# A change to a kernel

A Trainium2 kernel in raw Bass. Each change is traced through the code before it is run; then its result is given, and at the end why.

## The inputs

From the reference program:

~~~python
kernel_name = 'mk_gnn_ffn_d4_gnn_r32_24a8f5'
~~~

The reference program's inputs, by name, type and shape:

~~~text
x: float32 [3125, 256]
src: int32 [50000]
dst: int32 [50000]
edge_attr_64: float32 [50000, 64]
L0_gnn_W_fc: float32 [256, 256]
L0_gnn_W_e: float32 [64, 256]
L0_gnn_attn_h: float32 [8, 32]
L0_gnn_attn_e: float32 [8, 32]
L0_gnn_attn_t: float32 [8, 32]
L0_gnn_bias: float32 [8, 32]
L0_ffn_Wr: float32 [256, 8]
L0_ffn_br: float32 [8]
L0_ffn_W1: float32 [8, 256, 256]
L0_ffn_b1: float32 [8, 256]
L0_ffn_g1: float32 [8, 256]
L0_ffn_be1: float32 [8, 256]
L0_ffn_m1: float32 [8, 256]
L0_ffn_v1: float32 [8, 256]
L0_ffn_W2: float32 [8, 256, 256]
L0_ffn_b2: float32 [8, 256]
L0_ffn_g2: float32 [8, 256]
L0_ffn_be2: float32 [8, 256]
L0_ffn_m2: float32 [8, 256]
L0_ffn_v2: float32 [8, 256]
L0_ffn_Wo: float32 [8, 256, 256]
L0_ffn_bo: float32 [8, 256]
L1_gnn_Wq: float32 [256, 256]
L1_gnn_bq: float32 [256]
L1_gnn_Wk: float32 [256, 256]
L1_gnn_bk: float32 [256]
L1_gnn_Wv: float32 [256, 256]
L1_gnn_bv: float32 [256]
L1_gnn_Ws: float32 [256, 256]
L1_gnn_bs: float32 [256]
L1_gnn_Wl: float32 [3, 256, 256]
L1_gnn_bl: float32 [3, 256]
L1_gnn_Wr: float32 [3, 256, 256]
L1_gnn_gamma: float32 [3, 256]
L1_gnn_beta: float32 [3, 256]
L1_gnn_alpha_res: float32 []
L1_ffn_Wg: float32 [256, 8]
L1_ffn_bg: float32 [8]
L1_ffn_bias: float32 [8]
L1_ffn_W1: float32 [8, 256, 512]
L1_ffn_b1: float32 [8, 512]
L1_ffn_W2: float32 [8, 512, 256]
L1_ffn_b2: float32 [8, 256]
L2_gnn_W: float32 [256, 256]
L2_gnn_att_src: float32 [4, 64]
L2_gnn_att_dst: float32 [4, 64]
L2_gnn_bias: float32 [256]
L2_ffn_router_w: float32 [8, 256]
L2_ffn_w1: float32 [8, 256, 256]
L2_ffn_b1: float32 [8, 256]
L2_ffn_w2: float32 [8, 256, 256]
L2_ffn_b2: float32 [8, 256]
L3_gnn_W_in: float32 [256, 256]
L3_gnn_b_in: float32 [256]
L3_gnn_W_u0: float32 [320, 256]
L3_gnn_b_u0: float32 [256]
L3_gnn_W_u1: float32 [320, 256]
L3_gnn_b_u1: float32 [256]
L3_gnn_W_ro: float32 [256, 256]
L3_gnn_b_ro: float32 [256]
L3_ffn_W_fx: float32 [256, 512]
L3_ffn_b_fx: float32 [512]
L3_ffn_W_x: float32 [256, 512]
L3_ffn_b_x: float32 [512]
L3_ffn_W_slice: float32 [64, 64]
L3_ffn_b_slice: float32 [64]
L3_ffn_W_q: float32 [64, 64]
L3_ffn_W_k: float32 [64, 64]
L3_ffn_W_v: float32 [64, 64]
L3_ffn_W_out: float32 [512, 256]
L3_ffn_b_out: float32 [256]
L3_ffn_temperature: float32 [1, 8, 1, 1]
~~~

## The kernel

This version passes the check below. Parts that the changes do not touch are left out, as marked.

~~~python
from contextlib import ExitStack
import numpy as np
import concourse.bass as bass
from concourse import mybir
ALU = mybir.AluOpType
ACT = mybir.ActivationFunctionType
F32 = mybir.dt.float32
BF16 = mybir.dt.bfloat16
I32 = mybir.dt.int32
U32 = mybir.dt.uint32
AX_X = mybir.AxisListType.X
ds = bass.ds
P = 128
N = 3125
NT = -(-N // P)
NP_ = NT * P
E = 50000
D = 256
KD = D // P
EA = 64
STEPS = 416
GROUPS = 4
SPG = STEPS // GROUPS
# ... lines 24 to 26 left out
ER, EC = 125, E // 125
BIG = 1.0e30
NE = 8
CH = 5
TOK = CH * P
assert STEPS >= ROWS - 1 + NT - 1 and NT % CH == 0
AC = 272
# ... lines 34 to 40 stand in the diff
GP = Q * P
assert EC % BK == 0 and (NT + 1) * CB + P * BK < 1 << 24
assert ES >= (2 * NP_ + NE * (P - 1)) // P and ES % 3 == 0
assert STEPS % W == 0 and W == 4 * Q
class Order:
    def __init__(self, eng, sem, start=0):
        self.eng, self.sem, self.at = eng, sem, start
    def then(self, ins):
        ins.then_inc(self.sem, 1)
        self.at = self.at + 1
        return ins
    def wait(self):
        self.eng.wait_ge(self.sem, self.at)
    def link(self, ins):
        self.then(ins)
        self.wait()
# ... lines 57 to 61 left out
    def sem(self, name):
        s = self.nc.alloc_semaphore(name + "_" + str(self.nc.next_id()))
        self.sems.append(s)
        return s
    def sb(self, name, shape, dt):
        return self.ctx.enter_context(self.nc.sbuf_tensor(name + "_" + str(self.nc.next_id()), shape, dt))
    def ps(self, name, shape, dt=F32):
        return self.ctx.enter_context(self.nc.psum_tensor(name + "_" + str(self.nc.next_id()), shape, dt))
# ... lines 70 to 76 left out
def edge_steps(nc, g):
    with Phase(nc) as ph:
        sb, ps, sem = ph.sb, ph.ps, ph.sem
# ... lines 80 to 103 left out
        zero_rows = sb("zero_rows", [P, D], F32)
        cnt_ps = ps("cnt_ps", [P, NT + 1])
        loaded, consts, counted, summed, done, own, stored, gown = (
            sem(x) for x in ("loaded", "consts", "counted", "summed", "done", "own", "stored", "gown"))
        with nc.Block() as block:
            @block.sync
            def _(sp):
                sp.dma_start(dst_i[:], g.ins["dst_grid"]).then_inc(loaded, 16)
                sp.wait_ge(done, 1)
                with nc.allow_non_contiguous_dma("step tables of 4-byte elements"):
                    sp.dma_start(g.row_dram.rearrange("(g p) -> p g", g=GROUPS), g.row_b[:]).then_inc(stored, 16)
                    sp.dma_start(g.tile_dram.rearrange("(g p) -> p g", g=GROUPS), tile_i[:]).then_inc(stored, 16)
                sp.wait_ge(stored, 32)
                sp.dma_start(g.row_row[:], g.row_dram.rearrange("(a n) -> a n", a=1)).then_inc(stored, 16)
# ... lines 118 to 126 stand in the diff
                o.then(nc.gpsimd.memset(ones[:], 1.0))
                o.then(nc.gpsimd.memset(g.ident[:], 0.0))
                o.then(nc.gpsimd.memset(g.identb[:], 0.0))
                o.then(nc.gpsimd.iota(kcol[:], [[SPG, GROUPS]], 0, 1, allow_small_or_imprecise_dtypes=True))
                o.then(nc.gpsimd.iota(g.pidx[:], [[1, 1]], 0, 1, allow_small_or_imprecise_dtypes=True))
                o.then(nc.gpsimd.iota(g.lane[:], [[1, P]], 0, 0, allow_small_or_imprecise_dtypes=True))
                o.then(nc.gpsimd.iota(g.slot1[:], [[P, STEPS]], 1, 1, allow_small_or_imprecise_dtypes=True))
                o.then(nc.gpsimd.memset(zero_rows[:], 0.0))
                o.wait()
# ... lines 136 to 139 left out
            def _(dve):
                o = Order(dve, own)
                v = nc.vector
                dve.wait_ge(loaded, 16)
# ... lines 144 to 174 left out
            def _(pe):
                pe.wait_ge(counted, 1)
                nc.tensor.matmul(cnt_ps[:], ones[0:ER, :], cnt[:], start=True, stop=True).then_inc(summed, 1)
def slot_tables(nc, g):
    with Phase(nc) as ph:
        sb, ps, sem = ph.sb, ph.ps, ph.sem
# ... lines 181 to 187 left out
        same = sb("same", [SPG, GROUPS, P], BF16)
# ... lines 189 to 193 left out
        loaded, own, tabbed, turn, taken, sent, sames, fr, loc_out = (sem(x) for x in (
            "loaded", "own", "tabbed", "turn", "taken", "sent", "sames", "fr", "loc_out"))
        outs = [g.src_a, g.dst_a, g.loc_a, g.last_a]
        with nc.Block() as block:
            @block.gpsimd
            def _(pool):
                for q in range(GROUPS):
                    nc.gpsimd.indirect_dma_start(
                        out=ids_i[:, q, :, :].rearrange("p c l -> p (c l)"), out_offset=None, in_=g.ins["ids"],
                        in_offset=bass.IndirectOffsetOnAxis(ap=g.row_b[:, q:q + 1], axis=0)).then_inc(loaded, 16)
# ... lines 204 to 222 left out
            def _(dve):
# ... lines 224 to 227 left out
                dve.wait_ge(loaded, 16 * GROUPS)
                o.link(v.tensor_copy(ids_f[:], ids_i[:]))
                src, dst, nxt = (ids_f[:, :, c, :] for c in range(3))
                for q in range(GROUPS):
                    o.then(v.tensor_scalar(loc[:, q, :], dst[:, q, :], g.node0_b[:, q:q + 1], None, ALU.subtract))
                o.wait()
# ... lines 234 to 253 left out
                v.tensor_tensor(same[:], prev[:], tabs[:, 1, :, :], ALU.is_equal).then_inc(sames, 1)
                dve.wait_ge(sames, 1)
                v.tensor_scalar(cut[:], same[:], BIG, -BIG, ALU.mult, ALU.add).then_inc(sames, 1)
            @block.tensor
            def _(pe):
                pe.wait_ge(tabbed, 1)
                n = 0
                for q in range(GROUPS):
                    for b in range(2):
                        if n >= 2:
                            pe.wait_ge(taken, n - 1)
                        for c in range(2):
                            last = nc.tensor.transpose(turned[:, n % 2, c * P:c * P + SPG], tabs[:, 2 * b + c, q, :],
# ... lines 267 to 281 stand in the diff
                sp.dma_start(dst_i[:], g.ins["dst_grid"]).then_inc(loaded, 16)
                sp.dma_start(src_i[:], g.ins["src_grid"]).then_inc(loaded, 16)
                sp.wait_ge(cleared, 1)
                with nc.allow_non_contiguous_dma("one number a partition"):
                    sp.dma_start(g.head_i[1:ER, :], g.ins["dst_grid"][0:ER - 1, EC - 1:EC]).then_inc(loaded, 16)
                sp.dma_start(g.x[:], tile_rows(g.ins["x_in"])).then_inc(xin, 16)
# ... lines 288 to 311 stand in the diff
                o.then(v.tensor_copy(g.head[:], g.head_i[:]))
                o.then(v.tensor_scalar(lo_i[:], src_i[:], P - 1, None, ALU.bitwise_and))
                o.link(v.tensor_scalar(tile_i[:], dst_i[:], 7, None, ALU.arith_shift_right))
                o.then(v.tensor_copy(lo[:], lo_i[:]))
                o.then(v.tensor_scalar(first[:], dst[:], g.head[0:ER, :], None, ALU.is_equal))
                o.link(v.tensor_copy(tile[:], tile_i[:]))
                o.then(v.scalar_tensor_tensor(row[:], tile[:], -float(P), dst[:], ALU.mult, ALU.add))
                o.link(v.tensor_scalar(part[:], tile[:], -1.0, float(NT), ALU.mult, ALU.add))
                o.link(v.tensor_mul(part[:], part[:], first[:]))
                o.link(v.tensor_add(tile[:], tile[:], part[:]))
                o.then(v.scalar_tensor_tensor(src[:], tile[:], float(CB), src[:], ALU.mult, ALU.add))
                o.link(v.tensor_scalar(part[:], row[:], g.pidx[0:ER, :], None, ALU.subtract))
# ... lines 324 to 340 stand in the diff
    return ap.rearrange("(t p) c -> p t c", p=P)
def load_all(nc, ph, eng, pairs, name):
    s = ph.sem(name)
    for out, in_ in pairs:
        eng.dma_start(out, in_).then_inc(s, 16)
    return s, 16 * len(pairs)
def node_rows(nc, g, srcs, w_drams, cols, bias, sinks, ln=False, xn=None, xt=None, relu_add=None):
    S = len(srcs)
    K = S * KD
    NB = max(1, -(-cols // 512))
    DEPTH = 4 // NB
    by_act = bias is None
    with Phase(nc) as ph:
        sb, ps, sem = ph.sb, ph.ps, ph.sem
# ... lines 355 to 365 left out
        w_in, own, rows_set, var_set, std_set, turned, taken, multiplied, summed, evacuated, stored = (sem(x) for x in (
# ... lines 367 to 499 left out
def loaded(nc, engine, row, at, n, top):
    _, values = nc.values_load_multi_w_load_instructions(
        row[0:1, ds(at, n)], engines=(engine,), min_val=0, max_val=top,
        skip_runtime_bounds_check_because="the step tables are clamped to this range where they are made")
    return values
class Ring:
# ... lines 506 to 508 left out
        self.got = [ph.sem(f"{name}_got{b}") for b in range(Q)]
    def program(self, pool, table, used, at, kept=None):
        for n in range(STEPS // Q):
# ... lines 512 to 515 left out
            for j in range(Q):
                self.nc.gpsimd.indirect_dma_start(
                    out=self.rows[:, (n % Q) * Q + j, :], out_offset=None, in_=table,
                    in_offset=bass.IndirectOffsetOnAxis(ap=self.g.src_a[:, n * Q + j:n * Q + j + 1], axis=0)
                ).then_inc(self.got[n % Q], 16)
def edge_sum(nc, g, table, acc, extra, heads=0):
    X = extra.shape[2] if extra is not None else 0
    C = D + X
    with Phase(nc) as ph:
        sb, ps, sem = ph.sb, ph.ps, ph.sem
        ring = Ring(nc, ph, g, "edge", D)
# ... lines 527 to 531 left out
        zeroed, sel_set, extra_set, msg_set, summed, added, far_set = (sem(x) for x in (
            "zeroed", "sel_set", "extra_set", "msg_set", "summed", "added", "far_set"))
        share = 16 if table is None else 64
        with nc.Block() as block:
# ... lines 536 to 549 left out
            def _(sp):
                for n in range(STEPS // Q if table is None else 0):
                    b = n % Q
                    if n >= Q:
                        sp.wait_ge(msg_set, n - Q + 1)
                    sp.dma_start(ring.rows[:, b * Q:(b + 1) * Q, :].rearrange("p j d -> p (j d)"), g.slot_rows[n]
                                 ).then_inc(ring.got[b], 16)
            @block.vector
            def _(dve):
# ... lines 559 to 575 left out
                def body(i, more):
                    for b in range(Q):
                        if not X:
                            if b + 1 < Q:
                                prepare(i, b + 1)
                            elif more:
                                prepare(i + 1, 0)
                        add(i, b)
# ... lines 584 to 588 left out
                dve.wait_ge(added, STEPS + 8)
                v.tensor_tensor(acc[:, :, 0:C], acc[:, :, 0:C], odd[:], ALU.add).then_inc(zeroed, 1)
            @block.scalar
            def _(act):
                def measure(n):
                    if n >= 2:
                        act.wait_ge(sel_set, n - 1)
# ... lines 596 to 599 left out
                if X:
                    measure(0)
                    for n in range(STEPS // Q):
# ... lines 603 to 607 left out
                        nc.scalar.activation(sel[:, n % 2, :, :], far[:, n % 2, :, :], ACT.Relu, scale=-1.0, bias=1.0).then_inc(sel_set, 1)
            @block.tensor
            def _(pe):
                pe.sem_inc(summed, 8)
                with nc.tensor.Fori(0, LOOPS) as i:
                    for b in range(Q):
                        pe.wait_ge(sel_set, i * Q + b + 1)
# ... lines 615 to 617 left out
                        else:
                            pe.wait_ge(ring.got[b], i * share + share)
                        for j in range(Q):
                            n = b * Q + j
# ... lines 622 to 628 stand in the diff
        sb, ps, sem = ph.sb, ph.ps, ph.sem
        ring = Ring(nc, ph, g, "logit", width)
        locs = sb("locs", [P, Q, GP], BF16)
        sel_t = sb("sel_t", [P, 2, Q, P], F32)
        att = sb("att", [EA, W, P], F32) if attr_w is not None else None
        total = sb("total", [P, 2, Q, H], F32)
        prod = sb("prod", [P, Q, D], F32) if dot_scale else None
        ps_b = ps("ps_b", [P, 2, 2 if C > P else 1, 512])
# ... lines 637 to 643 stand in the diff
            return ps_b[:, b % 2, 0, j * P:j * P + C]
# ... lines 645 to 650 stand in the diff
                with nc.sync.Fori(0, LOOPS) as i:
                    for b in range(Q):
                        sp.wait_ge(sel_set, i * Q + b + 1)
                        sp.dma_start(locs[:, b, :], g.loc_slots[ds(i * (W * P) + b * GP, GP)].partition_broadcast(P)
                                     ).then_inc(locs_in[b], 16)
                        if attr_w is not None:
                            rows = loaded(nc, mybir.EngineType.SP, g.row_row, i * W + b * Q, Q, ROWS - 1)
                            sp.wait_ge(made, i * Q + b + 1)
                            for j in range(Q):
                                sp.dma_start(att[:, b * Q + j, :], g.ins["attr_t"][ds(rows[j], 1), :, :].rearrange("a e l -> (a e) l")
                                             ).then_inc(att_in[b], 16)
            @block.scalar
            def _(act):
                for n in range(STEPS // Q):
                    b = n % Q
# ... lines 666 to 671 stand in the diff
            def _(dve):
# ... lines 673 to 713 stand in the diff
                with nc.tensor.Fori(0, LOOPS) as i:
                    for b in range(Q):
                        tiles = loaded(nc, mybir.EngineType.PE, g.tile_row, i * W + b * Q, Q, NT - 1)
                        pe.wait_ge(sel_set, i * Q + b + 5)
                        pe.wait_ge(read, i * Q + b + 1)
                        if attr_w is not None:
# ... lines 720 to 726 left out
                        ins.then_inc(made, 1)
def segment_max(nc, g, logits, maxima, H):
    C = {8: 16, 4: 32, 1: 104}[H]
    CH_, L = C * H, STEPS // C
    S = L * P
    B4 = -(-L // 4)
    with Phase(nc) as ph:
        sb, ps, sem = ph.sb, ph.ps, ph.sem
# ... lines 735 to 739 left out
        through = sb("through", [CH_, 2], F32)
# ... lines 741 to 747 left out
        cut_in, own, laid, turned, kept, ended, lined, carried, begun, topped, back, taken = (sem(x) for x in (
            "cut_in", "own", "laid", "turned", "kept", "ended", "lined", "carried", "begun", "topped", "back", "taken"))
        with nc.Block() as block:
            @block.sync
            def _(sp):
                for c in range(C):
                    at = g.cut_slots[c * S:c * S + S + 1]
                    sp.dma_start(cut[c * H:(c + 1) * H, :], at.partition_broadcast(H)).then_inc(cut_in, 16)
                sp.wait_ge(cut_in, 16 * C)
# ... lines 757 to 799 left out
            def _(dve):
# ... lines 801 to 814 left out
                flat = lambda a: a.rearrange("a h c -> a (h c)")
# ... lines 816 to 825 left out
def mean_layers(nc, g, h, hr, rdeg, w, rows):
# ... lines 827 to 829 left out
    with Phase(nc) as ph:
        sb, ps, sem = ph.sb, ph.ps, ph.sem
# ... lines 832 to 842 left out
        based, used, summed, sel_set, combined, rectified, turned, taken, made, spread, final = (sem(x) for x in (
# ... lines 844 to 849 left out
            def _(sp):
                for k in range(L * T * CH):
                    t = NT if k // CH % T == 0 else k // CH % T - 1
                    c = k % CH
                    if k >= RC:
                        sp.wait_ge(used, k - RC + 1)
                    of = g.counts[t * CB:(t + 1) * CB, :].rearrange("(p n) a -> p (n a)", p=P)
                    sp.dma_start(blocks[:, k % RC, :, :].rearrange("p q n -> p (q n)"), of[:, c * CH * P:(c + 1) * CH * P]
                                 ).then_inc(blocks_in[k % RC], 16)
            @block.gpsimd
            def _(pool):
                nc.gpsimd.iota(behind[:], [[-P, NT]], 0, 0, allow_small_or_imprecise_dtypes=True).then_inc(based, 1)
# ... lines 862 to 976 left out
def bulk(nc, steps, loads=()):
    with Phase(nc) as ph:
        turn, loaded = ph.sem("turn"), ph.sem("loaded")
        with nc.Block() as block:
            @block.sync
            def _(sp):
                for out, in_ in loads:
                    sp.dma_start(out, in_).then_inc(loaded, 16)
                if loads:
                    sp.wait_ge(loaded, 16 * len(loads))
            @block.vector
            def _(dve):
                if loads:
                    dve.wait_ge(loaded, 16 * len(loads))
                for n, (who, make) in enumerate(steps):
                    if who == "v":
                        if n:
                            dve.wait_ge(turn, n)
                        make(nc.vector).then_inc(turn, 1)
            @block.scalar
            def _(act):
                if loads:
                    act.wait_ge(loaded, 16 * len(loads))
                for n, (who, make) in enumerate(steps):
                    if who == "a":
                        if n:
                            act.wait_ge(turn, n)
                        make(nc.scalar).then_inc(turn, 1)
def turn_weights(nc, g, wts, wts_t):
    with Phase(nc) as ph:
# ... lines 1007 to 1009 left out
        with nc.Block() as block:
            @block.vector
            def _(dve):
                with nc.vector.Fori(0, NT // CH) as i:
                    dve.wait_ge(turned, i)
                    nc.vector.tensor_copy(fixed[:], wts[:, ds(i * CH, CH), :]).then_inc(laid, 1)
            @block.tensor
            def _(pe):
                with nc.tensor.Fori(0, NT // CH) as i:
                    pe.wait_ge(laid, i + 1)
                    pe.wait_ge(taken, i * 2)
                    for j in range(CH):
                        ins = nc.tensor.transpose(ps_w[0:NE, j // 4, (j % 4) * P:(j % 4 + 1) * P], fixed[:, j, :], g.ident[:])
                    ins.then_inc(turned, 1)
            @block.scalar
            def _(act):
                with nc.scalar.Fori(0, NT // CH) as i:
                    act.wait_ge(turned, i + 1)
                    nc.scalar.activation(wts_t[:, ds(i * TOK, 512)], ps_w[0:NE, 0, :], ACT.Copy).then_inc(taken, 1)
                    nc.scalar.activation(wts_t[:, ds(i * TOK + 512, P)], ps_w[0:NE, 1, 0:P], ACT.Copy).then_inc(taken, 1)
def experts(nc, g, xt, hidden, w_last, b_last, wts, wts_t):
# ... lines 1031 to 1040 left out
    at = {k: n for n, k in enumerate(inner)}
# ... lines 1042 to 1044 left out
    with Phase(nc) as ph:
        sb, ps, sem = ph.sb, ph.ps, ph.sem
# ... lines 1047 to 1055 left out
        b_in, made, shaped, made_y, added, stored, wc_in, wt_in, put = (sem(x) for x in (
            "b_in", "made", "shaped", "made_y", "added", "stored", "wc_in", "wt_in", "put"))
        with nc.Block() as block:
            @block.sync
            def _(sp):
                sp.dma_start(b_out[:], b_last).then_inc(b_in, 16)
                for e in range(NE):
                    for l in range(L + 1):
                        wd = hidden[l][0] if l < L else w_last
                        sp.dma_start(ws[l][:, e, :, :], by_partition(wd[e])).then_inc(w_in[e], 16)
                for e in range(NE):
# ... lines 1067 to 1080 stand in the diff
                with nc.tensor.Fori(0, NT // CH) as i:
                    def inner_layer(e, l):
                        if l == 0:
                            pe.wait_ge(w_in[e], 16 * (L + 1))
                        else:
                            pe.wait_ge(shaped, i * NI + done[(e, l - 1)])
                        for m in range(dims[l + 1] // P):
                            for h in range(2):
# ... lines 1089 to 1096 left out
                                ins.then_inc(made, 1)
                    def outer_layer(e):
# ... lines 1099 to 1103 left out
                        for t in range(CH):
                            n = out_at[(e, t)]
                            pe.wait_ge(added, i * NO + max(n - 3, 0))
# ... lines 1107 to 1122 left out
            def _(act):
                with nc.scalar.Fori(0, NT // CH) as i:
                    act.wait_ge(made_y, i * NO)
                    nc.scalar.activation(wtc[:], wts_t[:, ds(i * TOK, TOK)], ACT.Copy).then_inc(wt_in, 1)
# ... lines 1127 to 1135 left out
            def _(dve):
                v = nc.vector
                with nc.vector.Fori(0, NT // CH) as i:
# ... lines 1139 to 1141 left out
                    dve.wait_ge(stored, i)
                    for n, (e, t) in enumerate(outer):
                        dve.wait_ge(made_y, i * NO + n + 1)
                        if e:
                            dve.wait_ge(added, i * NO + out_at[(e - 1, t)] + 1)
                        src = ps_y[:, n % 4, 0:D]
# ... lines 1148 to 1153 left out
                        ins.then_inc(added, 1)
                    dve.wait_ge(added, i * NO + NO)
                    xs = g.x[:, ds(i * CH, CH), :]
                    v.tensor_tensor(xs, xs, y[:], ALU.add).then_inc(stored, 1)
# ... lines 1158 to 1160 left out
def to_dram(nc, pairs):
    with Phase(nc) as ph:
        out = ph.sem("out")
        with nc.Block() as block:
            @block.sync
            def _(sp):
                for to, of in pairs:
                    sp.dma_start(to, of).then_inc(out, 16)
                sp.wait_ge(out, 16 * len(pairs))
def row_bc(ap, parts=P):
    return ap.partition_broadcast(parts)
def gnn0(nc, g):
    with Phase(nc) as ph:
        sb = ph.sb
        logits = sb("logits", [P, STEPS, 8], F32)
        wee = sb("wee", [EA, 8], F32)
        et = sb("et", [P, NT, 8], F32)
        with Phase(nc) as p2:
# ... lines 1179 to 1183 left out
            node_rows(nc, g, [g.x], [(g.ins["L0_gnn_W_fc"], 0, 0)], D, None, [(0, D, ft, g.tab8[:, 0:D])], ln=True)
            bulk(nc, head_dots(ft[:], ath[:], tmp[:], eh[:], 8) + head_dots(ft[:], att[:], tmp[:], et[:], 8) + [
                ("v", lambda v: v.tensor_mul(we[:], we[:], ate[0:EA, :])),
                ("v", lambda v: v.tensor_reduce(wee[:], we[:].rearrange("p (h d) -> p h d", h=8), AX_X, ALU.add))],
# ... lines 1188 to 1194 stand in the diff
            bulk(nc, [("v", lambda v: v.tensor_sub(logits[:], logits[:], maxima[:])),
                      ("a", lambda a: a.activation(logits[:], logits[:], ACT.Exp))])
        acc = sb("acc", [P, NT, AC], F32)
        edge_sum(nc, g, None, acc, logits, heads=8)
# ... lines 1199 to 1219 left out
        sb = ph.sb
# ... lines 1221 to 1241 left out
def top2(nc, g, w, oh, oh2, w0, w1, bias_rows=()):
    with Phase(nc) as ph:
        sb = ph.sb
        iota = sb("iota", [P, NE], F32)
# ... lines 1246 to 1270 left out
def assign_slots(nc, g, oh, oh2, slot, eid):
    with Phase(nc) as ph:
        sb, ps, sem = ph.sb, ph.ps, ph.sem
        before, ones = sb("before", [P, P], F32), sb("ones", [P, P], F32)
# ... lines 1275 to 1278 left out
        place, part = (sb(n, [P, NT, NE], F32) for n in ("place", "part"))
# ... lines 1280 to 1283 left out
        own, chosen, counted = sem("own"), sem("chosen"), sem("counted")
        flat = lambda a: a.rearrange("p a b -> p (a b)")
# ... lines 1286 to 1317 left out
            def _(pe):
                pe.wait_ge(chosen, 1)
                nc.tensor.matmul(ps_c[:, 0:NT * NE], ones[:], picked[:].rearrange("p t e -> p (t e)"), start=True, stop=True)
                nc.tensor.matmul(ps_r[:, 0:NT * NE], before[:], picked[:].rearrange("p t e -> p (t e)"), start=True, stop=True
                                 ).then_inc(counted, 1)
def routed_experts(nc, g, xn, w_first, func, b1, w_last, b_last, slot, eid, w0, w1, skip=False):
    F = w_first.shape[2]
    M = F // P
    R = 3
    with Phase(nc) as ph:
        sb, ps, sem = ph.sb, ph.ps, ph.sem
# ... lines 1329 to 1343 left out
        w_in, placed, turned, taken, made, shaped, made_y, added, mixed = (sem(x) for x in (
# ... lines 1345 to 1348 left out
        with nc.Block() as block:
            @block.gpsimd
            def _(pool):
                for c in range(2):
                    for t in range(NT):
# ... lines 1354 to 1359 stand in the diff
                    if t >= CH:
                        pool.wait_ge(mixed, 2 * (t - CH) + 4)
                    for c in range(2):
                        nc.gpsimd.indirect_dma_start(
                            out=back[:, t % CH, c, :], out_offset=None, in_=g.moe_y,
                            in_offset=bass.IndirectOffsetOnAxis(ap=slot[:, c, t:t + 1], axis=0)).then_inc(found[t % CH], 16)
            @block.sync
            def _(sp):
# ... lines 1368 to 1374 left out
                def load(i, j):
                    sp.dma_start(xs[:, j, :], g.moe_x[ds((i * R + j) * P, P), :]).then_inc(xs_in[j], 16)
                def load_first(j, e):
                    sp.dma_start(wf[:, j, :, :], w_first[ds(e, 1), :, :].rearrange("a (k p) c -> p (a k) c", p=P)).then_inc(wf_in[j], 16)
# ... lines 1379 to 1382 left out
                with nc.sync.Fori(0, ES // R - 1) as i:
                    es = loaded(nc, mybir.EngineType.SP, eid, i * R + R, R, NE - 1)
                    for j in range(R):
                        sp.wait_ge(turned, i * R + j + 1)
# ... lines 1387 to 1400 stand in the diff
                pe.sem_inc(made_y, R)
                def turn(i, j):
                    i, j = at(i, j)
                    pe.wait_ge(xs_in[j], i * 16 + 16)
# ... lines 1405 to 1408 left out
                def first(i, j):
# ... lines 1410 to 1418 left out
                    ins.then_inc(made, 1)
                def last(i, j, e):
                    pe.wait_ge(shaped, i * R + j + 1 + R)
                    pe.wait_ge(added, i * R + j + 1 + (2, 0, 1)[j])
# ... lines 1423 to 1426 left out
                def body(i, more):
                    es = loaded(nc, mybir.EngineType.PE, eid, i * R, R, NE - 1)
                    for j in range(R):
                        if more or j + 2 < R:
                            turn(i, j + 2)
                        if more or j + 1 < R:
                            first(i, j + 1)
                        last(i, j, es[j])
# ... lines 1435 to 1442 left out
            def _(act):
# ... lines 1444 to 1459 left out
                def body(i, more):
                    es = loaded(nc, mybir.EngineType.Activation, eid, i * R, R + 1, NE - 1)
                    for j in range(R):
                        if more or j + 2 < R:
                            take(i, j + 2)
                        if more or j + 1 < R:
                            shape(i, j + 1, es[j + 1])
# ... lines 1467 to 1499 left out
def gnn1(nc, g):
    with Phase(nc) as ph:
        sb = ph.sb
# ... lines 1503 to 1505 left out
        with Phase(nc) as p2:
            logits = p2.sb("logits", [P, STEPS, 1], F32)
# ... lines 1508 to 1557 left out
        sb = ph.sb
# ... lines 1559 to 1570 left out
        sb = ph.sb
# ... lines 1572 to 1586 left out
            logits, shift, loop_e = (p2.sb(n, [P, STEPS, 4], F32) for n in ("logits", "shift", "loop_e"))
# ... lines 1588 to 1602 left out
        own = lambda a: a.rearrange("p t (h d) -> p t h d", h=4)
# ... lines 1604 to 1623 left out
        sb = ph.sb
# ... lines 1625 to 1636 left out
        sb, ps, sem = ph.sb, ph.ps, ph.sem
        ring = Ring(nc, ph, g, "max", D)
        w = sb("w", [EA, D], F32)
        att = sb("att", [EA, W, P], F32)
        same = sb("same", [P, Q, GP], BF16)
# ... lines 1642 to 1649 left out
        stored = [sem(f"stored{b}") for b in range(Q)]
        w_in, zeroed, made, mixed, turned, ran, returned, taken = (sem(x) for x in (
            "w_in", "zeroed", "made", "mixed", "turned", "ran", "returned", "taken"))
        with nc.Block() as block:
            @block.gpsimd
            def _(pool):
                ring.program(pool, table, mixed, lambda n: 2 * n + 4)
# ... lines 1657 to 1700 left out
                def body(i, more):
                    for b in range(Q):
                        if b + 1 < Q:
                            turn(i, b + 1)
                        elif more:
                            turn(i + 1, 0)
                        if b + 2 < Q:
                            edges(i, b + 2)
                        elif more:
                            edges(i + 1, b + 2 - Q)
                        give_back(i, b)
# ... lines 1712 to 1756 left out
                def body(i, more):
                    scan(i, 0)
                    mix(i, 2)
                    scan(i, 1)
                    mix(i, 3)
                    scan(i, 2)
                    if more:
                        mix(i + 1, 0)
                    scan(i, 3)
                    if more:
                        mix(i + 1, 1)
# ... lines 1768 to 1773 left out
        sb, sem = ph.sb, ph.sem
        top = sb("top", [P, NT, D], F32)
        found = [sem(f"found{q}") for q in range(CH)]
        added = sem("added")
        with nc.Block() as block:
            @block.gpsimd
            def _(pool):
                for n in range(NT):
                    nc.gpsimd.indirect_dma_start(
                        out=top[:, n, :], out_offset=None, in_=g.seg_rows,
                        in_offset=bass.IndirectOffsetOnAxis(ap=g.seg_end[:, n:n + 1], axis=0)).then_inc(found[n // CH], 16)
            @block.vector
            def _(dve):
                for q in range(CH):
                    dve.wait_ge(found[q], CH * 16)
                    at = hv[:, q * CH:(q + 1) * CH, :]
                    nc.vector.tensor_tensor(at, at, top[:, q * CH:(q + 1) * CH, :], ALU.add).then_inc(added, 1)
def gnn3(nc, g):
    with Phase(nc) as ph:
        sb = ph.sb
# ... lines 1794 to 1801 left out
    H, G, C = 8, 64, 64
# ... lines 1803 to 1805 left out
        sb = ph.sb
# ... lines 1807 to 1817 left out
    sb = ph.sb
# ... lines 1819 to 1827 left out
        made, zed = p2.sem("made"), p2.sem("zed")
        with nc.Block() as block:
            @block.gpsimd
            def _(pool):
                nc.gpsimd.memset(wsl[:], 0.0).then_inc(zed, 1)
                nc.gpsimd.memset(tok[:], 0.0).then_inc(zed, 1)
                nc.gpsimd.iota(real[:], [[P, NT]], 0, 1, allow_small_or_imprecise_dtypes=True).then_inc(made, 1)
# ... lines 1835 to 1843 left out
        sb, ps, sem = p2.sb, p2.ps, p2.sem
# ... lines 1845 to 1856 left out
        ones, xc_in, mid, midded, lmade, lread, zset, eset, wset, fmade, fset, tmade, ttaken, smade, sread, own = (
            sem(x) for x in ("ones", "xc_in", "mid", "midded", "lmade", "lread", "zset", "eset", "wset", "fmade", "fset",
                             "tmade", "ttaken", "smade", "sread", "own"))
# ... lines 1860 to 1967 left out
    sb, ps, sem = ph.sb, ph.ps, ph.sem
# ... lines 1969 to 1975 left out
    at = sb("at", [G, H, G], F32)
# ... lines 1977 to 1980 left out
    w_in, own, pe_own = sem("w_in"), sem("own"), sem("pe_own")
    flat = lambda a: a.rearrange("p h g -> p (h g)")
    with nc.Block() as block:
        @block.sync
        def _(sp):
            for t, s_ in ((wq[:], g.ins["L3_ffn_W_q"]), (wk[:], g.ins["L3_ffn_W_k"]), (wv[:], g.ins["L3_ffn_W_v"]),
                          (wout[:], g.ins["L3_ffn_W_out"].rearrange("(h c) d -> c h d", c=C))):
                sp.dma_start(t, s_).then_inc(w_in, 16)
            sp.wait_ge(w_in, 64)
# ... lines 1990 to 2026 left out
        def _(act):
            act.wait_ge(own, 12)
            nc.scalar.activation(at[:], at[:], ACT.Exp).then_inc(own, 1)
# ... lines 2030 to 2061 left out
def slices_out(nc, g, ph, wt, mix, M):
    sb, ps, sem = ph.sb, ph.ps, ph.sem
# ... lines 2064 to 2066 left out
    b_in, laid, made, added, biased = (sem(x) for x in ("b_in", "laid", "made", "added", "biased"))
    with nc.Block() as block:
        @block.sync
        def _(sp):
            sp.dma_start(bias[:], row_bc(g.ins["L3_ffn_b_out"])).then_inc(b_in, 16)
            sp.wait_ge(b_in, 16)
        @block.scalar
        def _(act):
            with nc.scalar.Fori(0, NT // CH) as i:
                act.wait_ge(made, i * CH)
                nc.scalar.activation(wc[:], wt[:, :, ds(i * TOK, TOK)], ACT.Copy).then_inc(laid, 1)
        @block.tensor
        def _(pe):
            with nc.tensor.Fori(0, NT // CH) as i:
                pe.wait_ge(laid, i + 1)
                for t in range(CH):
                    pe.wait_ge(added, i * CH + max(t - 3, 0))
                    for m in range(M):
                        ins = nc.tensor.matmul(ps_o[:, t % 4, 0:D], wc[:, m, t * P:(t + 1) * P], mix[:, m, :],
                                               start=m == 0, stop=m == M - 1)
                    ins.then_inc(made, 1)
        @block.vector
        def _(dve):
            v = nc.vector
            dve.wait_ge(b_in, 16)
            v.tensor_tensor(g.x[:], g.x[:], bias[:].unsqueeze(1).broadcast_to([P, NT, D]), ALU.add).then_inc(biased, 1)
            dve.wait_ge(biased, 1)
            with nc.vector.Fori(0, NT // CH) as i:
                for t in range(CH):
                    dve.wait_ge(made, i * CH + t + 1)
                    xs = g.x[:, ds(i * CH + t, 1), :].rearrange("p a d -> p (a d)")
                    v.tensor_tensor(xs, xs, ps_o[:, t % 4, 0:D], ALU.add).then_inc(added, 1)
STAGES = [gnn0, ffn0, gnn1, ffn1, gnn2, ffn2, gnn3, ffn3]
def build(nc, ins, out, first=0, last=8):
# ... lines 2101 to 2104 left out
    with ExitStack() as ctx:
        def sb(name, shape, dt=F32):
            return ctx.enter_context(nc.sbuf_tensor(name, shape, dt))
# ... lines 2108 to 2116 left out
        g.tab8 = dram("tab8", [NP_, D + 8])
        g.tab4 = dram("tab4", [NP_, D + 4])
        g.slot_rows = dram("slot_rows", [STEPS // Q, P, Q * D])
        g.moe_x = dram("moe_x", [ES * P, D])
        g.moe_y = dram("moe_y", [ES * P, D])
# ... lines 2122 to 2128 left out
        g.tile_row = sb("tile_row", [1, STEPS], I32)
        g.row_b = sb("row_b", [SPG, GROUPS], I32)
        g.node0_b = sb("node0_b", [SPG, GROUPS])
        g.src_a = sb("src_a", [P, STEPS], I32)
        g.dst_a = sb("dst_a", [P, STEPS])
        g.loc_a = sb("loc_a", [P, STEPS])
# ... lines 2135 to 2140 stand in the diff
        g.head = sb("head", [P, 1])
        g.zeros = sb("zeros", [P, CN // CH])
# ... lines 2143 to 2149 stand in the diff
def layout(x):
    ap = {}
    src, dst = np.asarray(x["src"]), np.asarray(x["dst"])
    pad = EP - E
    dst_p = np.pad(dst, (0, pad), constant_values=1 << 20)
# ... lines 2155 to 2190 left out
~~~

## The check

Each version is built for the chip and then run in the instruction-level simulator with its race detector on. The run must end, and the outputs must be finite and agree with the reference within bounds. A version can fail by a data race, a semaphore race, a deadlock, NaN or inf, wrong values, a read of memory that it has not written, or a refusal by the build. The simulator fills memory that was never written with NaN and refuses most reads of bytes that still belong to an earlier tile.

## Change 1, to the kernel above

~~~diff
--- before.py
+++ after.py
@@ -34,7 +34,7 @@
 W = 16
 Q = 4
 ES = 57
-BK = 16
+BK = 40
 CN = NT * P
 CB = P * CN
 LOOPS = STEPS // W
@@ -118,9 +118,7 @@
                 sp.dma_start(g.tile_row[:], g.tile_dram.rearrange("(a n) -> a n", a=1)).then_inc(stored, 16)
                 sp.wait_ge(consts, 2)
                 sp.dma_start(g.seg_rows[SLOTS:SLOTS + P, :], zero_rows[:]).then_inc(stored, 16)
-                for n in range(ES):
-                    sp.dma_start(g.moe_x[n * P:(n + 1) * P, :], zero_rows[:]).then_inc(stored, 16)
-                sp.wait_ge(stored, 80 + 16 * ES)
+                sp.wait_ge(stored, 80)
             @block.gpsimd
             def _(pool):
                 o = Order(pool, gown)
@@ -267,15 +265,12 @@
                                                        g.ident[0:SPG, 0:SPG])
                         last.then_inc(turn, 1)
                         n += 1
-def pair_counts(nc, g):
-    NB = EC // BK
+def pair_places(nc, g):
     with Phase(nc) as ph:
         sb, sem = ph.sb, ph.sem
         src_i, dst_i, lo_i, tile_i = (sb(n, [ER, EC], I32) for n in ("src_i", "dst_i", "lo_i", "tile_i"))
         src, dst, lo, tile, row, first, part = (sb(n, [ER, EC], F32) for n in ("src", "dst", "lo", "tile", "row", "first", "part"))
-        at, dump, same, again = (sb(n, [ER, NB, BK], F32) for n in ("at", "dump", "same", "again"))
-        loaded, own, cleared, dumped, zeroed, xin = (sem(x) for x in ("loaded", "own", "cleared", "dumped", "zeroed", "xin"))
-        flat = lambda a: a.rearrange("p b j -> p (b j)")
+        loaded, own, cleared, xin = (sem(x) for x in ("loaded", "own", "cleared", "xin"))
         with nc.Block() as block:
             @block.sync
             def _(sp):
@@ -288,24 +283,13 @@
                 sp.wait_ge(xin, 16)
             @block.gpsimd
             def _(pool):
-                nc.gpsimd.memset(g.zeros[:], 0.0).then_inc(zeroed, 1)
-                nc.gpsimd.iota(flat(dump[:]), [[0, NB], [1, BK]], (NT + 1) * CB, BK, allow_small_or_imprecise_dtypes=True).then_inc(dumped, 1)
-            @block.scalar
-            def _(act):
-                act.wait_ge(zeroed, 1)
-                act.wait_ge(xin, 16)
-                for t in range(NT + 1):
-                    act.dma_start(g.counts[t * CB:(t + 1) * CB, :].rearrange("(p q c) a -> p q (c a)", p=P, q=CH),
-                                  g.zeros[:].unsqueeze(1).broadcast_to([P, CH, CN // CH])).then_inc(g.filled, 16)
-                act.dma_start(g.counts[(NT + 1) * CB:(NT + 1) * CB + P * BK, :].rearrange("(p c) a -> p (c a)", p=P),
-                              g.zeros[:, 0:BK]).then_inc(g.filled, 16)
+                nc.gpsimd.memset(g.zeros[:], 0.0)
             @block.vector
             def _(dve):
                 o = Order(dve, own)
                 v = nc.vector
                 v.memset(g.head_i[:], -1).then_inc(cleared, 1)
                 o.then(v.memset(g.put_n[:], 1.0))
-                o.then(v.memset(again[:], 0.0))
                 dve.wait_ge(loaded, 48)
                 o.then(v.tensor_copy(src[:], src_i[:]))
                 o.then(v.tensor_copy(dst[:], dst_i[:]))
@@ -324,17 +308,7 @@
                 o.then(v.scalar_tensor_tensor(src[:], lo[:], float(CN - 1), src[:], ALU.mult, ALU.add))
                 o.link(v.tensor_mul(part[:], part[:], first[:]))
                 o.link(v.tensor_sub(row[:], row[:], part[:]))
-                o.link(v.tensor_add(flat(at[:]), src[:], row[:]))
-                n = g.put_n[:].rearrange("p (b j) -> p b j", j=BK)
-                for d in range(1, BK):
-                    o.link(v.tensor_tensor(same[:, :, 0:BK - d], at[:, :, d:BK], at[:, :, 0:BK - d], ALU.is_equal))
-                    o.then(v.tensor_tensor(n[:, :, 0:BK - d], n[:, :, 0:BK - d], same[:, :, 0:BK - d], ALU.add))
-                    o.link(v.tensor_tensor(again[:, :, d:BK], again[:, :, d:BK], same[:, :, 0:BK - d], ALU.max))
-                dve.wait_ge(dumped, 1)
-                o.link(v.tensor_sub(dump[:], dump[:], at[:]))
-                o.link(v.tensor_mul(dump[:], dump[:], again[:]))
-                o.link(v.tensor_add(at[:], at[:], dump[:]))
-                o.link(v.tensor_copy(g.put_at[:], flat(at[:])))
+                o.link(v.tensor_add(g.place[:], src[:], row[:]))
 def by_partition(ap):
     return ap.rearrange("(k p) c -> p k c", p=P)
 def tile_rows(ap):
@@ -622,7 +596,7 @@
                             rhs = msg[:, b % 2, j, :] if X else ring.rows[:, n, :]
                             pe.wait_ge(added, i * W + n + 1)
                             nc.tensor.matmul(ps_a[:, n % 8, 0:C], sel[:, b % 2, j, :], rhs, start=True, stop=True).then_inc(summed, 1)
-def edge_logits(nc, g, table, width, node_cols, logits, value0, key0, second=None, attr_w=None, dot_scale=None):
+def edge_logits(nc, g, table, width, node_cols, logits, value0, key0, second=None, attr_w=None, dot_scale=None, pairs=False):
     C = node_cols.shape[2]
     H = logits.shape[2]
     with Phase(nc) as ph:
@@ -637,7 +611,11 @@
         locs_in = [sem(f"locs_in{b}") for b in range(Q)]
         att_in = [sem(f"att_in{b}") for b in range(Q)] if attr_w is not None else None
         kept = [sem(f"kept{b}") for b in range(Q)]
-        sel_set, made, read, own = (sem(x) for x in ("sel_set", "made", "read", "own"))
+        sel_set, made, read, own, merged, dumped = (sem(x) for x in ("sel_set", "made", "read", "own", "merged", "dumped"))
+        NB = EC // BK
+        equal = sb("equal", [ER, 4, EC], F32) if pairs else None
+        later = sb("later", [ER, NB, BK], F32) if pairs else None
+        dump = sb("dump", [ER, EC], F32) if pairs else None
         def product(b, j):
             if C > P:
                 return ps_b[:, b % 2, j // 2, (j % 2) * 256:(j % 2) * 256 + C]
@@ -645,6 +623,9 @@
         with nc.Block() as block:
             @block.gpsimd
             def _(pool):
+                if pairs:
+                    nc.gpsimd.iota(dump[:].rearrange("p (b j) -> p b j", j=BK), [[0, NB], [1, BK]], (NT + 1) * CB, BK,
+                                   allow_small_or_imprecise_dtypes=True).then_inc(dumped, 1)
                 ring.program(pool, table, read, lambda n: n + 3, kept)
             @block.sync
             def _(sp):
@@ -666,6 +647,12 @@
                     act.wait_ge(ring.got[b], (n // Q) * 64 + 64)
                     act.dma_start(g.slot_rows[n].rearrange("p (j d) -> p j d", d=D),
                                   ring.rows[:, b * Q:(b + 1) * Q, value0:value0 + D]).then_inc(kept[b], 16)
+                    if pairs:
+                        for k in range(n * (NT + 1) * CH // (STEPS // Q), (n + 1) * (NT + 1) * CH // (STEPS // Q)):
+                            act.dma_start(g.counts[k * P * CH * P:(k + 1) * P * CH * P, :].rearrange("(p c) a -> p (c a)", p=P),
+                                          g.zeros[:]).then_inc(g.filled, 16)
+                        if n < ES:
+                            act.dma_start(g.moe_x[n * P:(n + 1) * P, :], g.zeros[:, 0:D]).then_inc(g.filled, 16)
                 for b in range(Q):
                     act.wait_ge(kept[b], LOOPS * 16)
             @block.vector
@@ -673,41 +660,71 @@
                 v = nc.vector
                 dve.sem_inc(sel_set, 4)
                 dve.sem_inc(read, 2)
-                def select(i, b):
-                    dve.wait_ge(locs_in[b], i * 16 + 16)
+                o = Order(dve, merged)
+                def select(n):
+                    b = n % Q
+                    dve.wait_ge(locs_in[b], (n // Q) * 16 + 16)
                     v.tensor_scalar(sel_t[:, b % 2, :, :].rearrange("p j e -> p (j e)"), locs[:, b, :],
                                     g.pidx[:], None, ALU.is_equal).then_inc(sel_set, 1)
-                def combine(i, b):
-                    at = logits[:, ds(i * W + b * Q, Q), :]
-                    dve.wait_ge(made, i * Q + b + 5)
-                    dve.wait_ge(ring.got[b], i * 64 + 64)
+                def combine(n):
+                    b = n % Q
+                    at = logits[:, n * Q:n * Q + Q, :]
+                    dve.wait_ge(made, n + 5)
+                    dve.wait_ge(ring.got[b], (n // Q) * 64 + 64)
                     if dot_scale:
                         for j in range(Q):
                             ins = v.tensor_tensor_reduce(prod[:, j, :], ring.rows[:, b * Q + j, key0:key0 + D], product(b, j),
                                                          dot_scale, 0.0, ALU.mult, ALU.add, total[:, b % 2, j, :])
                         ins.then_inc(own, 1)
-                        dve.wait_ge(own, i * Q + b + 1)
+                        dve.wait_ge(own, n + 1)
                         v.tensor_copy(at, total[:, b % 2, :, :]).then_inc(read, 1)
                     else:
                         both = ps_b[:, b % 2, 0, :].rearrange("p (j c) -> p j c", c=P)
                         v.tensor_tensor(total[:, b % 2, :, :], ring.rows[:, b * Q:(b + 1) * Q, key0:key0 + H],
                                         both[:, :, 0:H], ALU.add).then_inc(own, 1)
                         if second is not None:
-                            v.tensor_copy(second[:, ds(i * W + b * Q, Q), :], both[:, :, H:2 * H])
-                        dve.wait_ge(own, i * Q + b + 1)
+                            v.tensor_copy(second[:, n * Q:n * Q + Q, :], both[:, :, H:2 * H])
+                        dve.wait_ge(own, n + 1)
                         v.scalar_tensor_tensor(at, total[:, b % 2, :, :], 0.2, total[:, b % 2, :, :], ALU.mult, ALU.max
                                                ).then_inc(read, 1)
-                def body(i, more):
-                    for b in range(Q):
-                        if b + 1 < Q:
-                            select(i, b + 1)
-                        elif more:
-                            select(i + 1, 0)
-                        combine(i, b)
-                select(0, 0)
-                with nc.vector.Fori(0, LOOPS - 1) as i:
-                    body(i, True)
-                body(LOOPS - 1, False)
+                def compare(d, chain):
+                    dve.wait_ge(merged, o.at - 1)
+                    at = equal[:, 2 * chain + d % 2, :]
+                    o.then(v.tensor_tensor(at[:, d:EC], g.place[:, d:EC], g.place[:, 0:EC - d], ALU.is_equal))
+                def merge(d, chain):
+                    dve.wait_ge(merged, o.at - 1)
+                    o.then(v.tensor_tensor(g.put_n[:, d:EC], g.put_n[:, d:EC], equal[:, 2 * chain + d % 2, d:EC], ALU.add))
+                def mark(d):
+                    dve.wait_ge(merged, o.at - 1)
+                    again = equal[:, d % 2, :].rearrange("p (b j) -> p b j", j=BK)
+                    o.then(v.tensor_tensor(later[:, :, 0:BK - d], later[:, :, 0:BK - d], again[:, :, d:BK], ALU.max))
+                def pair_work(n):
+                    for d in range(2 * n + 1, min(2 * n + 3, EC // 2 + 1)):
+                        compare(d, 0)
+                        if d > 1:
+                            merge(EC - d + 1, 1)
+                        if d < EC // 2:
+                            compare(EC - d, 1)
+                        merge(d, 0)
+                        if d < BK:
+                            mark(d)
+                if pairs:
+                    o.then(v.memset(later[:], 0.0))
+                    o.link(v.memset(equal[:], 0.0))
+                select(0)
+                for n in range(STEPS // Q):
+                    if n + 1 < STEPS // Q:
+                        select(n + 1)
+                    combine(n)
+                    if pairs:
+                        pair_work(n)
+                if pairs:
+                    flat = later[:].rearrange("p b j -> p (b j)")
+                    dve.wait_ge(dumped, 1)
+                    o.link(v.tensor_sub(dump[:], dump[:], g.place[:]))
+                    o.link(v.tensor_mul(dump[:], dump[:], flat))
+                    o.link(v.tensor_add(dump[:], dump[:], g.place[:]))
+                    o.link(v.tensor_copy(g.put_at[:], dump[:]))
             @block.tensor
             def _(pe):
                 pe.sem_inc(made, 4)
@@ -1067,14 +1084,14 @@
                     sp.wait_ge(w_in[e], 16 * (L + 1))
             @block.gpsimd
             def _(pool):
-                pool.wait_ge(g.filled, 16 * (NT + 2))
+                pool.wait_ge(g.filled, 16 * ((NT + 1) * CH + ES))
                 for b in range(EC // BK):
                     if b:
                         pool.wait_ge(put, 16 * BK * b)
                     for j in range(b * BK, (b + 1) * BK):
                         nc.gpsimd.indirect_dma_start(
                             out=g.counts, out_offset=bass.IndirectOffsetOnAxis(ap=g.put_at[:, j:j + 1], axis=0),
-                            in_=g.put_n[:, j:j + 1], in_offset=None, compute_op=ALU.add).then_inc(put, 16)
+                            in_=g.put_n[:, j:j + 1], in_offset=None).then_inc(put, 16)
                 pool.wait_ge(put, 16 * EC)
             @block.tensor
             def _(pe):
@@ -1188,7 +1205,7 @@
                 loads=[(ath[:], row_bc(g.ins["L0_gnn_attn_h"])), (att[:], row_bc(g.ins["L0_gnn_attn_t"])),
                        (ate[:], row_bc(g.ins["L0_gnn_attn_e"])), (we[:], g.ins["L0_gnn_W_e"])])
             to_dram(nc, [(tile_rows(g.tab8[:, D:D + 8]), eh[:])])
-        edge_logits(nc, g, g.tab8, D + 8, et, logits, 0, D, attr_w=wee[:])
+        edge_logits(nc, g, g.tab8, D + 8, et, logits, 0, D, attr_w=wee[:], pairs=True)
         with Phase(nc) as p2:
             maxima = p2.sb("maxima", [P, STEPS, 8], F32)
             segment_max(nc, g, logits, maxima, 8)
@@ -1354,6 +1371,9 @@
                         nc.gpsimd.indirect_dma_start(
                             out=g.moe_x, out_offset=bass.IndirectOffsetOnAxis(ap=slot[:, c, t:t + 1], axis=0),
                             in_=xn[:, t, :], in_offset=None).then_inc(placed, 16)
+                for n in range(ES):
+                    pool.wait_ge(added, n + 1 + R)
+                    pool.dma_start(g.moe_y[n * P:(n + 1) * P, :], y[:, n % R, :]).then_inc(out[n % R], 16)
                 for b in range(R):
                     pool.wait_ge(out[b], 16 * (ES // R))
                 for t in range(NT):
@@ -1387,14 +1407,6 @@
                         load(i + 1, j)
                         sp.wait_ge(made, i * R + j + 1 + R)
                         load_first(j, es[j])
-                        sp.wait_ge(added, i * R + j + 1 + R)
-                        sp.dma_start(g.moe_y[ds((i * R + j) * P, P), :], y[:, j, :]).then_inc(out[j], 16)
-                for j in range(R):
-                    n = ES - R + j
-                    sp.wait_ge(added, n + 1 + R)
-                    sp.dma_start(g.moe_y[n * P:(n + 1) * P, :], y[:, j, :]).then_inc(out[j], 16)
-                for b in range(R):
-                    sp.wait_ge(out[b], 16 * (ES // R))
             @block.tensor
             def _(pe):
                 pe.sem_inc(made, R)
@@ -2135,6 +2147,7 @@
         g.last_a = sb("last_a", [P, STEPS])
         g.x = sb("x", [P, NT, D])
         g.counts = dram("counts", [(NT + 1) * CB + P * BK, 1])
+        g.place = sb("place", [ER, EC])
         g.put_at = sb("put_at", [ER, EC], I32)
         g.put_n = sb("put_n", [ER, EC])
         g.head_i = sb("head_i", [P, 1], I32)
@@ -2143,7 +2156,7 @@
         g.filled = nc.alloc_semaphore("filled")
         edge_steps(nc, g)
         slot_tables(nc, g)
-        pair_counts(nc, g)
+        pair_places(nc, g)
         for stage in STAGES[first:last]:
             stage(nc, g)
         to_dram(nc, [(tile_rows(out), g.x[:])])
~~~

### Trace

1. The diff, in order.
 - `BK` goes from 16 to 40.
 - `edge_steps` drops the `moe_x` zero fill from SP; its wait becomes 80.
 - `pair_counts` becomes `pair_places`: the counts fill, duplicate merging and `again`/`dump` leave, and `g.place` is written. The `g.zeros` memset loses its increment.
 - `edge_logits` gains `pairs`, semaphores `merged` and `dumped`, buffers `equal`, `later`, `dump`, an iota on Pool and fills on ACT. Its DVE loop is unrolled and runs `pair_work`.
 - `experts` changes the `filled` target and drops `compute_op=ALU.add`.
 - `gnn0` passes `pairs=True`.
 - `routed_experts` moves the `moe_y` stores from SP to Pool.
 - `g.place` is allocated, and `pair_places` is called.

2. Constants. N=3125 gives NT=25, CN=3200, CB=409600, EC=400, NB=10. 400 % 40 = 0. (NT+1)·CB + 128·40 = 10654720, below 2^24 = 16777216, so fp32 places stay exact and the asserts hold.

3. `edge_steps` count. SP's remaining increments of `stored` are two table stores, two row loads and one `seg_rows` store: 5·16 = 80, which equals the wait. It closes.

4. Is `g.zeros` written before use? `nc.gpsimd.memset(g.zeros[:], 0.0)` is in the block of `pair_places`; its first reader is ACT in the later block of `edge_logits`. Passing code ends blocks with compute that nothing waits on (`then_inc(zeroed, 1)` at the end of `edge_sum`, read by later phases), so the block boundary carries that order. What the boundary emits is not printed; nothing printed speaks against it.

5. Zero fill. `range(n * 130 // 104, (n + 1) * 130 // 104)`: n=0 gives k=0; n=3 gives 3 and 4; n=103 gives 128 and 129. All 130 pieces occur once. A piece is 128·640 = 81920 elements, and 130·81920 = 10649600 = 26·CB. `g.zeros` is [128, 640], so the shapes match. `moe_x` gets n = 0..56, 57 DMAs of 256 columns. `filled` reaches 16·(130+57), exactly the target in `experts`. The dump area stays unfilled, but the scatter is now a plain write, and the printed `blocks` loads read t from 0 to NT only.

6. Does a plain scatter give the right count? `compare(d)` sets `equal[j]` where place j equals place j−d; `merge` adds it to `put_n[j]`. So `put_n[j]` becomes 1 plus the earlier copies in the row, and the last copy holds the total. `mark` sets `later[j-d]` inside a block of 40, sending all but the block's last copy to dump slots. Blocks are ordered by `pool.wait_ge(put, 16 * BK * b)`, so the last block's value stands. Dump slots `(NT+1)*CB + 40*p + j` differ within a block. Rows continuing the previous row's node still go to tile NT. The arithmetic closes.

7. Are all distances covered? `pair_work(n)` takes d=2n+1 and 2n+2 up to 200: n=0 gives 1, 2; n=99 gives 199, 200; n≥100 is empty. Chain 1 compares 399 down to 201 and merges each one turn later; d=200 merges 201. Every distance 1..399 is merged once.

8. Ordering in `pair_work`. Each helper does `dve.wait_ge(merged, o.at - 1)`: all earlier instructions of the order are complete except the newest. The question is whether the newest one ever touches the helper's bytes.
 - d=1: compare(1,0), compare(399,1), merge(1,0), mark(1). merge(1,0) leaves only compare(399,1) open, which writes `equal` slot 3. mark(1) leaves only merge(1,0) open; both read slot 1.
 - d=2: compare(2,0) writes slot 0 while mark(1) reads slot 1. merge(399,1) leaves compare(2,0) open, so merge(1,0) on `put_n` is complete. compare(398,1) writes slot 2 while merge(399,1) reads slot 3. merge(2,0) leaves only compare(398,1) open, so merge(399,1) is complete.

9. A middle trip, d=100, with no mark: compare(100,0) leaves merge(99,0) open, slot 0 against slot 1. merge(301,1) leaves compare(100,0) open, so merge(99,0) is complete. compare(300,1) separates the two merges, and merge(100,0) finds merge(301,1) complete. This closes by the compare standing between the merges.

10. Last trip, d=200: compare(200,0) is issued, then merge(201,1). `if d < EC // 2` is 200 < 200, false, so no compare follows. merge(200,0) comes next and waits for `o.at - 1`, which excludes exactly merge(201,1). merge(201,1) reads and writes `g.put_n[:, 201:400]`; merge(200,0) reads and writes `g.put_n[:, 200:400]`. They overlap on 199 columns with no wait between completion of the first and start of the second. No other DVE instruction lies between them: `select` and `combine` are outside `pair_work`.

11. Could the in-order DVE queue order them? The Trainium skill's VectorE page says the DRAIN does not make a same-engine read-after-write safe; without a semaphore, a following read measured stale columns on trn2. The kernel's `link` chains likewise wait before each dependent DVE operation. Nothing orders this pair, and it occurs on every run.

12. Remaining places.
 - The tail after the loop uses `link` at each step and waits `dumped` for Pool's iota; `put_n` is read in a later block.
 - Extra SBUF per partition is 6400+1600+1600+1600 = 11200 bytes; the full total cannot be formed because allocations are left out.
 - The unrolled `select` and `combine` have the old values with n = i·Q+b.
 - In `routed_experts`, Pool waits `added >= n+1+R`, stores `y[:, n % R]`, raises `out[n % R]`, then waits 16·19 per slot before gathering. 57/3 = 19, so the counts agree. The DVE side of `out` is left out.

13. Weighing. The scatter, fills and moved stores close on the printed lines. The one certain fault is the unordered pair of read-modify-writes on `put_n` at d=200, in `gnn0`'s `edge_logits`. The race detector should report that pair before any wrong count could reach an output. The forecast is a data race.

Verdict before the run: it fails with a data race (chance of passing: 10 in 100).

### Result

The version failed with a data race.

~~~text
RaceCondition: Single-core race (core 0)
READ(put_n) without proper synchronization with prior op WRITE(put_n) which is DVE instruction #1347, but this READ is only synchronized with DVE instructions through #1346.
Prior Instruction I-5575 : DVE TensorTensor wait:S[merged_1150]>=836 out=[dt.float32@put_n_set+201:[[400, 125], [1, 199]]] in=[dt.float32@put_n_set+201:[[400, 125], [1, 199]], dt.float32@equal_1152_set+1401:[[1600, 125], [1, 199]]] op=AluOpType.add  update:S[merged_1150]++1
Current Instruction I-5577 : DVE TensorTensor wait:S[merged_1150]>=837 out=[dt.float32@put_n_set+200:[[400, 125], [1, 200]]] in=[dt.float32@put_n_set+200:[[400, 125], [1, 200]], dt.float32@equal_1152_set+200:[[1600, 125], [1, 200]]] op=AluOpType.add  update:S[merged_1150]++1
~~~

## Trying a fix

Step 10 found this fault. I-5575 is `merge(201, 1)`, the 838th increment of `merged`; I-5577 is `merge(200, 0)`, which waits for 837, hence #1346 instead of #1347. Where `d < EC // 2` skips the separating compare, the repair must supply a wait for 838.

~~~diff
--- before.py
+++ after.py
@@ -706,4 +706,6 @@
                         if d < EC // 2:
                             compare(EC - d, 1)
+                        else:
+                            o.wait()
                         merge(d, 0)
                         if d < BK:
~~~

At d=200 `o.wait()` waits for `merged` at 838, so `merge(201, 1)` is complete before `merge(200, 0)` touches `put_n`. All other distances keep their separating compare. The wait adds no increment and no buffer, and its count is raised by instructions already issued, so it cannot deadlock. The remaining risk is a fault that this race hid, in the later plain scatter or the `moe_y` stores on Pool, whose `out` waits on DVE are left out. Chance of passing: 82 in 100.

The patched version passed the check.

The run confirms that the wait ends the race and that the scatter, fills and moved stores pass as well; the patched version was not run on a chip. It cures the fault: only the overlap of the two merges at d = 200 is given up, and that overlap was the fault. The printed code shows no second place to mend, since elsewhere a compare separates the merges.

## Why change 1 failed

The deciding rule, a completion wait for a dependent read on the same engine, comes from the message. Before the change, `pair_counts` kept it with `o.link`, which waited for every earlier instruction in the order before the next update of `n`.

The Trainium skill's VectorE page measured stale reads for a one-column statistic and a tile's tail. This read trails the writer across nearly the same columns, so whether sums would go stale on a chip stays unclear.

The trace in hindsight. Step 10 decided it, and the message confirmed its pair. Step 4 rested on an inference about what the block boundary orders, and step 12 left the DVE side of `out` and the space total open. The patched version alters none of these places: that it was built settles the space total, and that it passed settles the other two doubts for the simulator only. The trace named no second fault, and the run showed none.

To carry over. When interleaved chains rely on a wait that leaves the newest instruction open, check each trip, the first and last above all, for a guard that drops the instruction standing between two dependent accesses to the same buffer.
